# A change to a kernel

A Trainium2 kernel in Tile for eight cores. Each change is traced through the code before it is run; then its result is given, and at the end why.

## The inputs

From the reference program:

~~~python
kernel_name = 'mk_flamingo_gated_d2_seqx_r4_cd4c29'
~~~

The reference program's inputs, by name, type and shape, before any split over the cores:

~~~text
x: bfloat16 [1, 2048, 256]
ctx_1024: bfloat16 [1, 1601, 256]
g_xattn: bfloat16 [2]
g_ffn: bfloat16 [2]
L0_xattn_Wq: bfloat16 [256, 256]
L0_xattn_bq: bfloat16 [256]
L0_xattn_Wkv: bfloat16 [256, 512]
L0_xattn_bkv: bfloat16 [512]
L0_xattn_Wo: bfloat16 [256, 256]
L0_xattn_bo: bfloat16 [256]
L0_ffn_weight: bfloat16 [256, 256]
L0_ffn_bias: bfloat16 [256]
L1_xattn_w_q: bfloat16 [256, 1024]
L1_xattn_w_k: bfloat16 [256, 1024]
L1_xattn_w_v: bfloat16 [256, 1024]
L1_xattn_w_o: bfloat16 [1024, 256]
L1_ffn_router_w: bfloat16 [8, 256]
L1_ffn_w1: bfloat16 [8, 256, 512]
L1_ffn_w2: bfloat16 [8, 512, 256]
~~~

## The kernel

This version passes the check below.

~~~python
import math
import ml_dtypes
import numpy as np
import concourse.bass as bass
from concourse import mybir
BF = mybir.dt.bfloat16
F32 = mybir.dt.float32
ACTF = mybir.ActivationFunctionType
ALU = mybir.AluOpType
AX = mybir.AxisListType
GROUPS = [list(range(8))]
NK = 1601
NKT = 13
NKP = 1664
LAST = NK - 12 * 128
EIGHT = ("core_a", "core_b", "hbm")
def input_shard_spec():
    return {
        "L1_xattn_w_k": (None, EIGHT),
        "L1_xattn_w_v": (None, EIGHT),
    }
def _b(a):
    return np.asarray(a, np.float32).astype(ml_dtypes.bfloat16)
def _pieces(v, n):
    out, rest = [], np.asarray(v, np.float64)
    for _ in range(n):
        p = _b(rest).astype(np.float64)
        out.append(p)
        rest = rest - p
    return out
def _tables():
    slopes = np.asarray([2.0 ** (-8.0 * (h + 1) / 16) for h in range(16)], np.float32)
    s1, s2 = _pieces(slopes, 2)
    ident = np.eye(128)
    u = np.zeros((128, 4, 4, 16))
    mask = np.zeros((128, 4))
    for r in range(4):
        mask[16 * r : 16 * r + 16, r] = 0.25
    for h in range(16):
        g, r = divmod(h, 4)
        for ll in range(16):
            u[ll, g, r, ll] = s1[h]
            u[16 + ll, g, r, ll] = s2[h]
    kaug = np.zeros((64, NKP))
    j = np.arange(NK)
    hi, lo = (j // 128) * 128, j % 128
    kaug[0, :NK] = kaug[1, :NK] = hi
    kaug[2, :NK] = kaug[3, :NK] = lo
    kaug[4:7, :NK] = 1.0
    iota8 = np.tile(np.arange(8.0), (128, 1))
    static = np.concatenate([ident, u.reshape(128, 256), iota8, mask], axis=1)
    qaug = np.zeros((8, 64, 2, 2, 4, 4, 128))
    dper = np.zeros((8, 128, 128))
    l = np.arange(256)
    jl = np.arange(128)
    for c in range(8):
        ic = np.maximum(8 * l + c - 447, 0).astype(np.float64)
        for h in range(16):
            g, r = divmod(h, 4)
            a = _pieces((s1[h] + s2[h]) * ic, 3)
            rows = [np.full(256, -s1[h]), np.full(256, -s2[h])] * 2 + a
            for i, v in enumerate(rows):
                v = v.reshape(2, 128)
                qaug[c, i, 0, :, g, r] = v
                qaug[c, i, 1, :, g, r] = -v
        for ll in range(16):
            dper[c, ll] = dper[c, 16 + ll] = 2.0 * np.minimum(jl - 8 * ll - c - 1, 0)
    return _b(static), _b(kaug), _b(qaug), _b(dper)
S_ID, S_U, S_IO, S_MK, S_W = 0, 128, 384, 392, 396
def _units():
    order = [(0, 0), (1, 0), (0, 3), (0, 1), (0, 2), (1, 3), (1, 1), (1, 2)]
    quads = [(0, t, g, kt) for t, g in order for kt in range(NKT)]
    pairs = [(1, t, p, kt) for t in range(2) for p in range(8) for kt in range(NKT)]
    return [quads[u : u + 2] for u in range(0, len(quads), 2)] + [pairs[u : u + 4] for u in range(0, len(pairs), 4)]
STEP = 1
def kernel(tc, ins, outs):
    nc = tc.nc
    pe, dve, act, pool, sp = nc.tensor, nc.vector, nc.scalar, nc.gpsimd, nc.sync
    static, kaug_np, qaug_np, d_np = _tables()
    c_static = nc.inline_tensor(static, name="c_static")
    c_kaug = nc.inline_tensor(kaug_np, name="c_kaug")
    c_qaug = nc.inline_tensor(qaug_np, name="c_qaug")
    c_d = nc.inline_tensor(d_np, name="c_d")
    x_d, ctx_d, out_d = ins["x"], ins["ctx_1024"], outs[0]
    pid = nc.scalar.partition_id()
    from contextlib import ExitStack
    with ExitStack() as es:
        cp = es.enter_context(tc.sbuf_pool(name="const", bufs=1))
        wk = es.enter_context(tc.sbuf_pool(name="work", bufs=2))
        pp = es.enter_context(tc.sbuf_pool(name="probs", bufs=4))
        ups = es.enter_context(tc.psum_pool(name="units", bufs=3))
        mps = es.enter_context(tc.psum_pool(name="misc", bufs=1))
        acp = es.enter_context(tc.psum_pool(name="accs", bufs=1))
        def T(shape, dt, name, pool_=cp, **kw):
            return pool_.tile(shape, dt, name=name, **kw)
        def M(name, dt=F32):
            return mps.tile([128, 512 if dt == F32 else 1024], dt, name=name, tag="m")
        early = [True]
        def U(name, dt=F32):
            return ups.tile([128, 2, 512 if dt == F32 else 1024], dt, name=name, tag="u")
        def BG(dt=F32):
            return U("bg", dt)[:, 0, :] if early[0] else M("bg", dt)
        def warm(dst, n, w=512, start=True):
            for _ in range(n):
                pe.matmul(
                    dst, zz[:, 0:128], zz[:, 0:w], start=start, stop=True, skip_group_check=True
                )
        cst = T([128, S_W], BF, "cst")
        ctx = cp.tile([128, NKT, 256], BF, name="ctx", tag="ctxy")
        xb = T([128, 2, 256], BF, "xb")
        xv = x_d[0].rearrange("(t p c) d -> p t c d", p=128, c=8)
        dtab = T([128, 128], BF, "dtab")
        qd = cp.tile([128, 2, 2, 4, 4, 128], BF, name="qd", tag="w2")
        k0 = cp.tile([128, 4, NKP], BF, name="k0", tag="k0h")
        zz = T([128, 512], BF, "zz")
        dve.memset(zz[:].bitcast(F32), 0.0)
        def wtile(name, ko, n):
            return T([128, ko, n], BF, "w_" + name)
        def wload(t_, name, eng):
            return eng.dma_start(out=t_[:], in_=ins[name][:, :].rearrange("(k p) n -> p k n", p=128))
        latest, mid_exp = [None], [None]
        def after(inst):
            if latest[0] is not None:
                tc.add_manual_dep(
                    inst if isinstance(inst, mybir.Instruction) else inst.ins, latest[0],
                    mybir.DependencyInfo(mybir.DependencyClass.Sync, mybir.DependencyReason.DATA),
                    reason="paced by the attention units",
                )
            return inst
        wkv = wtile("kv", 2, 512)
        wq = wtile("q", 2, 256)
        bqs = T([1, 256], BF, "bqs")
        gts = T([128, 4], BF, "gts")
        dve.memset(gts[:], 0.0)
        tg0 = T([128, 4], F32, "tg0")
        def ctx_load(a, b):
            sp.dma_start(out=ctx[:, a:b, :], in_=ctx_d[0, 128 * a : 128 * b, :].rearrange("(k p) d -> p k d", p=128))
        wkv_d = ins["L0_xattn_Wkv"].rearrange("(k p) n -> p k n", p=128)
        qa_d = c_qaug[bass.ds(pid, 1)].rearrange("o i s t g r l -> (o i) s t g (r l)")
        ctx_load(0, 4)
        act.dma_start(out=xb[:, 0, :], in_=xv[:, 0, bass.ds(pid, 1), :].rearrange("p o d -> p (o d)"))
        sp.dma_start(out=cst[:], in_=c_static[:, :])
        sp.dma_start(out=wkv[:, :, 0:256], in_=wkv_d[:, :, 0:256])
        wload(wq, "L0_xattn_Wq", sp)
        act.activation(tg0[:], gts[:], ACTF.Exp)
        act.dma_start(out=dtab[:], in_=c_d[bass.ds(pid, 1)].rearrange("o p f -> p (o f)"))
        act.dma_start(out=qd[64:128, :, 0, 0].rearrange("p s r l -> p s (r l)"), in_=qa_d[:, :, 0, 0])
        pool.dma_start(out=bqs[:], in_=ins["L0_xattn_bq"].rearrange("(o d) -> o d", o=1))
        pool.dma_start(out=k0[64:128, 0, :], in_=c_kaug[:, :])
        ctx_load(4, 8)
        sp.dma_start(out=wkv[:, :, 256:512], in_=wkv_d[:, :, 256:512])
        ctx_load(8, 12)
        sp.dma_start(out=ctx[0:LAST, 12, :], in_=ctx_d[0, 1536:NK, :])
        ident = cst[:, S_ID : S_ID + 128]
        utab = cst[:, S_U : S_U + 256].rearrange("p (g r l) -> p g r l", g=4, r=4)
        mask = cst[0:64, S_MK : S_MK + 4]
        iota8 = cst[:, S_IO : S_IO + 8]
        bias = T([1, 512], BF, "bias")
        onesr = T([1, 128], BF, "onesr")
        dve.memset(onesr[:], 1.0)
        mhalf = T([128, 1], F32, "mhalf")
        rcs = T([128, 4, 16], F32, "rcs")
        ones = T([128, 1], BF, "ones")
        dve.memset(ones[:], 1.0)
        flag = T([1, 1], mybir.dt.int32, "flag")
        dve.memset(mhalf[:], -0.5)
        B_O, B_F = 0, 256
        bos = T([1, 512], BF, "bos")
        ctxT = T([128, 2, NKP], BF, "ctxT")
        pool.memset(ctxT[:, :, NK:NKP], 0.0)
        v0 = T([128, NKT, 16, 17], BF, "v0")
        pool.memset(v0[:, :, :, 16:17], 1.0)
        wkl, wvl = wtile("k1", 2, 128), wtile("v1", 2, 128)
        wo0, wf = wtile("o0", 2, 256), wtile("f", 2, 256)
        wq1, wo1 = wtile("q1", 2, 1024), wtile("o1", 8, 256)
        bv = T([128, 2], BF, "bv")
        rwb = T([8, 256], BF, "rwb")
        w1 = cp.tile([128, 8, 2, 512], BF, name="w1", tag="w1")
        w2 = None
        tg = T([128, 4], F32, "tg")
        def aug_loads(gs, ts):
            for g in gs:
                sp.dma_start(out=k0[64:128, g, :], in_=c_kaug[:, :])
            for t in ts:
                for sg in range(2):
                    act.dma_start(
                        out=qd[64:128, sg, t].rearrange("p g r l -> p (g r l)"),
                        in_=qa_d[:, sg, t].rearrange("i g f -> i (g f)"),
                    )
        def late_loads():
            for g in (3, 1, 2):
                sp.dma_start(out=k0[64:128, g, :], in_=c_kaug[:, :])
            wload(wkl, "L1_xattn_w_k", sp)
            wload(wvl, "L1_xattn_w_v", sp)
            sp.dma_start(out=bos[:, 0:256], in_=ins["L0_xattn_bo"].rearrange("(o d) -> o d", o=1))
            sp.dma_start(out=bos[:, 256:512], in_=ins["L0_ffn_bias"].rearrange("(o d) -> o d", o=1))
            sp.dma_start(out=bv[:], in_=ins["L0_xattn_bkv"][256:512].rearrange("(k p) -> p k", p=128))
            sp.dma_start(out=gts[:, 0:2], in_=ins["g_xattn"][:].partition_broadcast(128))
            sp.dma_start(out=gts[:, 2:4], in_=ins["g_ffn"][:].partition_broadcast(128))
            wload(wo0, "L0_xattn_Wo", sp)
            sp.dma_start(out=rwb[:], in_=ins["L1_ffn_router_w"][:, :])
            wload(wq1, "L1_xattn_w_q", sp)
            wload(wo1, "L1_xattn_w_o", sp)
        def load_w1():
            after(sp.dma_start(out=w1[:], in_=ins["L1_ffn_w1"].rearrange("e (k p) f -> p e k f", p=128)))
        def load_w2():
            nonlocal w2
            w2 = cp.tile([128, 8, 4, 256], BF, name="w2", tag="w2")
            sp.dma_start(out=w2[:], in_=ins["L1_ffn_w2"].rearrange("e (k p) f -> p e k f", p=128))
        def bias0():
            pool.tensor_copy(bias[0:1, B_F : B_F + 256], bos[:, 256:512])
            psb = BG()
            for k in range(2):
                pe.matmul(psb[0:1, 0:256], bv[:, k : k + 1], wo0[:, k, :], start=k == 0, stop=k == 1)
            dve.tensor_tensor(bias[0:1, B_O : B_O + 256], psb[0:1, 0:256], bos[:, 0:256], ALU.add)
            act.activation(tg[:], gts[:], ACTF.Tanh)
        def ctx_chunk(c):
            kts = range(4 * c, min(4 * c + 4, NKT))
            w = sum(128 if k < 12 else LAST for k in kts)
            split = c == 0
            if not split:
                ps = BG(BF)
            for d in range(2):
                o = 0 if split else 512 * d
                if split:
                    ps = BG(BF)
                for i, k in enumerate(kts):
                    n = 128 if k < 12 else LAST
                    pe.transpose(ps[:, o + i * 128 : o + i * 128 + n], ctx[0:n, k, d * 128 : d * 128 + 128], ident[0:n, 0:n])
                if split:
                    (dve.tensor_copy if d == 0 else act.copy)(ctxT[:, d, 0:w], ps[:, 0:w])
            if not split:
                act.copy(ctxT[:, :, c * 512 : c * 512 + w], ps[:].rearrange("p (d w) -> p d w", d=2)[:, :, 0:w])
        def k0_packed(c):
            ps = BG()
            w = min(512, NKP - 512 * c)
            cols = slice(512 * c, 512 * c + w)
            for k in range(2):
                pe.matmul(ps[:, 0:w], wkv[:, k, 64:192], ctxT[:, k, cols], start=k == 0, stop=k == 1)
            dve.tensor_copy(kst[:, cols], ps[:, 0:w])
            if c % 2:
                cols = slice(512 * (c - 1), 512 * c + w)
                for i in range(2):
                    sp.dma_start(out=k0[0:64, 1 + i, cols], in_=kst[64 * i : 64 * i + 64, cols])
        def evac(dst, src, on_act):
            (act.copy if on_act else dve.tensor_copy)(dst, src)
        def k0_chunk(g, c, on_act=False):
            ps = BG()
            w = min(512, NKP - 512 * c)
            cols = slice(512 * c, 512 * c + w)
            for k in range(2):
                pe.matmul(
                    ps[0:64, 0:w], wkv[:, k, 64 * g : 64 * g + 64], ctxT[:, k, cols], start=k == 0, stop=k == 1
                )
            evac(k0[0:64, g, cols], ps[0:64, 0:w], on_act)
        def v0_chunk(i, on_act=False):
            kts = range(2 * i, min(2 * i + 2, NKT))
            ps = BG()
            for n, kt in enumerate(kts):
                for k in range(2):
                    pe.matmul(
                        ps[:, 256 * n : 256 * n + 256], ctxT[:, k, 128 * kt : 128 * kt + 128], wkv[:, k, 256:512],
                        start=k == 0, stop=k == 1,
                    )
            n = len(kts)
            evac(
                v0[:, 2 * i : 2 * i + n, :, 0:16],
                ps[:, 0 : 256 * n].rearrange("p (n h d) -> p n h d", n=n, h=16),
                on_act,
            )
        def rstd_of(mv, name):
            ve = wk.tile([128, 1], F32, name=name + "ve")
            dve.tensor_scalar(ve[:], mv[:, 1:2], 1e-5, None, ALU.add)
            rs = wk.tile([128, 1], F32, name=name + "rs")
            pool.tensor_tensor(rs[:], ve[:], mhalf[:], ALU.pow)
            return rs
        def ln_stats(x_ap, name):
            st = wk.tile([128, 6], F32, name=name + "st")
            after(dve.bn_stats(st[:], x_ap))
            mv = wk.tile([128, 2], F32, name=name + "mv")
            dve.bn_aggr(mv[:], st[:])
            return mv, rstd_of(mv, name)
        def ln_apply(x_ap, ms, name, dt=BF):
            xn = wk.tile([128, 256], dt, name=name + "xn")
            dve.tensor_scalar(xn[:], x_ap, ms[0][:, 0:1], ms[1][:], ALU.subtract, ALU.mult)
            return xn
        def transposed(src, n, name, ps=None, out=None, i0=0):
            if out is None:
                out = wk.tile([128, n, 128], BF, name=name)
            if ps is None:
                ps = M(name + "p", BF)
            for i in range(n):
                pe.transpose(ps[:, 128 * i : 128 * i + 128], src[:, 128 * (i0 + i) : 128 * (i0 + i) + 128], ident)
            dve.tensor_copy(out[:, i0 : i0 + n, :], ps[:, 0 : 128 * n].rearrange("p (n w) -> p n w", n=n))
            return out
        def keep(gen, box):
            box.append((yield from gen))
        def run(gen):
            for _ in gen:
                pass
        X = [T([128, 256], F32, f"x_{t}") for t in range(2)]
        def q0_group(ps, xT, t, g):
            o = ps[0:64, 0:128]
            cols = slice(64 * g, 64 * g + 64)
            for k in range(2):
                pe.matmul(o, wq[:, k, cols], xT[:, k, :], start=k == 0, stop=False)
            pe.matmul(o, bqs[:, cols], onesr[:], start=False, stop=True)
            dst = qd[0:64, 0, t, g]
            dve.tensor_tensor(
                dst, o.unsqueeze(1).to_broadcast([64, 4, 128]), mask.unsqueeze(2).to_broadcast([64, 4, 128]), ALU.mult
            )
            dve.tensor_copy(qd[0:64, 1, t, g], dst)
        def q0_proj(t):
            ms = ln_stats(xb[:, t, :], "l0")
            yield 1
            xn = ln_apply(xb[:, t, :], ms, "l0")
            yield 1
            xT = transposed(xn, 2, f"xT0{t}")
            yield 1
            for g in (0, 3, 1, 2):
                q0_group(M("q0p"), xT, t, g)
                yield 1
        def score0(t, g, kt, dst):
            l0, l1 = 128 * t, 128 * t + 128
            x0, x1 = 16 * kt + 56, 16 * kt + 72
            cx0, cx1 = max(x0, l0), min(x1, l1)
            ops = []
            lhs = k0[:, g, 128 * kt : 128 * kt + 128]
            re = min(max(x1, l0), l1)
            if re > l0:
                ops.append((lhs, qd[:, 0, t, g, :, 0 : re - l0], l0, re))
            if re < l1:
                ops.append((lhs, qd[:, 1, t, g, :, re - l0 :], re, l1))
            if cx1 > cx0:
                ops.append((dtab, utab[:, g, :, cx0 - x0 : cx1 - x0], cx0, cx1))
            for i, (a, b, s, e) in enumerate(ops):
                pe.matmul(
                    dst[:, :, s - l0 : e - l0], a, b, start=i == 0, stop=i == len(ops) - 1,
                    skip_group_check=len(ops) > 1,
                )
        def score1(t, p, kt, dst):
            pe.matmul(dst, k1[:, p, 128 * kt : 128 * kt + 128], q1d[t][:, p], start=True, stop=True)
        def attend(tasks):
            accs = {}
            def pv(h):
                unit, pt, width = h
                flat = pt[:].rearrange("p b w -> p (b w)")
                while unit:
                    layer, t, p, kt = unit.pop(0)
                    s = width - len(unit) - 1
                    nh, dh = (4, 16) if layer == 0 else (2, 64)
                    dd = dh + 1
                    if kt == 0:
                        accs[0] = acp.tile([128, 512], F32, name="acc", tag="acc")[:, 0 : nh * dd]
                    rows = 128 if kt < 12 else LAST
                    for b in range(nh):
                        v = v0[0:rows, kt, nh * p + b, :] if layer == 0 else v1[0:rows, p, kt, b, :]
                        c = 128 * (nh * s + b)
                        pe.matmul(
                            accs[0][:, dd * b : dd * b + dd],
                            flat[0:rows, c : c + 128],
                            v,
                            start=kt == 0 and b == 0,
                            stop=kt == NKT - 1,
                            skip_group_check=True,
                        )
                    if kt == NKT - 1:
                        av = accs[0].rearrange("p (b d) -> p b d", b=nh)
                        rc = rcs[:, 2 * layer + t, nh * p : nh * p + nh].unsqueeze(2)
                        dve.reciprocal(rc, av[:, :, dh:dd])
                        dve.tensor_tensor(
                            OO[layer][t][:, nh * p : nh * p + nh, :], av[:, :, 0:dh], rc.to_broadcast([128, nh, dh]), ALU.mult
                        )
                        return False
                return True
            bg, chains = [], []
            def chain_step():
                if chains and next(chains[0], 0) == 0:
                    chains.pop(0)
            def fill(i):
                unit = units[i]
                ps = U("un")
                flat = ps[:].rearrange("p b w -> p (b w)")
                n = 1024 * len(unit) // (4 if unit[0][0] else 2)
                for s, (layer, t, p, kt) in enumerate(unit):
                    if layer == 0:
                        score0(t, p, kt, flat[:, 512 * s : 512 * s + 512].rearrange("p (r l) -> p r l", r=4))
                    else:
                        score1(t, p, kt, flat[:, 256 * s : 256 * s + 256].rearrange("p (r l) -> p r l", r=2))
                pt = pp.tile([128, 2, 512], BF, name="pt", tag="pt")
                latest[0] = act.activation(pt[:].rearrange("p b w -> p (b w)")[:, 0:n], flat[:, 0:n], ACTF.Exp).ins.name
                held.append((list(unit), pt, len(unit)))
                if i == 84:
                    mid_exp[0] = latest[0]
            held = []
            units = _units()
            i = 0
            while i < len(units):
                step = STEP if i >= 6 else 1
                early[0] = i < 7
                n0 = len(held)
                for j in range(i, min(i + step, len(units))):
                    fill(j)
                    for f in tasks.get(("mid", j), []):
                        f()
                    bg += tasks.get(("bg", j), [])
                    if ("chain", j) in tasks:
                        chains.append(tasks["chain", j])
                extra = []
                if bg:
                    extra.append(bg.pop(0))
                if chains:
                    extra.append(chain_step)
                if bg and step == 2:
                    extra.append(bg.pop(0))
                if chains and step == 2:
                    extra.append(chain_step)
                if i < 6:
                    n0 = max(0, len(held) - (3 if i < 4 else 2))
                while n0:
                    if pv(held[0]):
                        held.pop(0)
                        n0 -= 1
                    if extra:
                        extra.pop(0)()
                for f in extra:
                    f()
                i += step
            for h in held:
                while not pv(h):
                    pass
            assert not bg and not chains
        def guard_flag():
            ok = wk.tile([128, 64], F32, name="ok")
            r = rcs[:].rearrange("p a h -> p (a h)")
            dve.tensor_scalar(ok[:], r, 1e18, None, ALU.is_le)
            dve.scalar_tensor_tensor(ok[:], r, 1e-24, ok[:], ALU.is_ge, ALU.mult)
            okm = wk.tile([128, 1], BF, name="okm")
            dve.tensor_reduce(okm[:], ok[:], AX.X, ALU.min)
            ps = M("okp")
            pe.matmul(ps[0:1, 0:1], okm[:], ones[:], start=True, stop=True)
            dve.tensor_scalar(flag[:], ps[0:1, 0:1], 127.5, None, ALU.is_lt)
        def safe_attention(layer, t, O):
            dd = 17 if layer == 0 else 65
            dh = dd - 1
            for h in range(16):
                S = cp.tile([128, NKP], F32, name="S", tag="w1")
                p, b = divmod(h, 2)
                for lo, hi in ((0, 1024), (1024, NK)):
                    if layer == 0:
                        g, r = divmod(h, 4)
                        qs = [qd[:, 0, t, g, r, :], qd[:, 1, t, g, r, :]]
                        kk = k0[:, g, :]
                    else:
                        qs, kk = [q1d[t][:, p, b, :]], k1[:, p, :]
                    for n, q in enumerate(qs):
                        ps = U("un")
                        for i in range(2):
                            c0, c1 = lo + 512 * i, min(lo + 512 * i + 512, hi)
                            pe.matmul(ps[:, i, 0 : c1 - c0], q, kk[:, c0:c1], start=True, stop=True)
                        flat = ps[:].rearrange("p b w -> p (b w)")[:, 0 : hi - lo]
                        if n == 0:
                            dve.tensor_copy(S[:, lo:hi], flat)
                        else:
                            dve.tensor_tensor(S[:, lo:hi], flat, S[:, lo:hi], ALU.min)
                nm = wk.tile([128, 1], F32, name="nm")
                dve.tensor_reduce(nm[:], S[:, 0:NK], AX.X, ALU.max, negate=True)
                acc = M("acc")
                for i, (lo, hi) in enumerate(((0, 1024), (1024, NK))):
                    P = pp.tile([128, 2, 512], BF, name="pt", tag="pt")
                    Pf = P[:].rearrange("p b w -> p (b w)")
                    act.activation(Pf[:, 0 : hi - lo], S[:, lo:hi], ACTF.Exp, bias=nm[:, 0:1])
                    ps = U("un", BF)
                    PT = pp.tile([128, 2, 512], BF, name="pt", tag="pt")
                    kts = range(8 * i, min(8 * i + 8, NKT))
                    for kt in kts:
                        n = 128 if kt < 12 else LAST
                        c = 128 * (kt - 8 * i)
                        pe.transpose(ps[0:n, 0, c : c + 128], Pf[:, c : c + n], ident)
                    PTf = PT[:].rearrange("p b w -> p (b w)")
                    full = 1024 if i == 0 else 512
                    dve.tensor_copy(PTf[:, 0:full], ps[:, 0, 0:full])
                    if i == 1:
                        dve.tensor_copy(PTf[0:LAST, 512:640], ps[0:LAST, 0, 512:640])
                    for kt in kts:
                        n = 128 if kt < 12 else LAST
                        c = 128 * (kt - 8 * i)
                        v = v0[0:n, kt, h, :] if layer == 0 else v1[0:n, p, kt, b, :]
                        pe.matmul(acc[:, 0:dd], PTf[0:n, c : c + 128], v, start=kt == 0, stop=kt == NKT - 1)
                rc = wk.tile([128, 1], F32, name="src")
                dve.reciprocal(rc[:], acc[:, dh:dd])
                dve.tensor_scalar(O[:, h, :], acc[:, 0:dh], rc[:, 0:1], None, ALU.mult)
        def safe_path():
            nonlocal k0, w1, w2, qd
            latest[0] = None
            k0 = cp.tile([128, 4, NKP], BF, name="k0", tag="k0h")
            qd = cp.tile([128, 2, 2, 4, 4, 128], BF, name="qd", tag="w2")
            aug_loads(range(4), (0, 1))
            for g in range(4):
                for c in range(4):
                    k0_chunk(g, c)
            for t in range(2):
                run(q0_proj(t))
                safe_attention(0, t, O0[t])
                run(out_proj0(t, O0[t]))
                run(ffn0(t))
                run(q1_proj(t))
                safe_attention(1, t, O1[t])
                run(out_proj1(t, O1[t]))
            w1 = cp.tile([128, 8, 2, 512], BF, name="w1", tag="w1")
            sp.dma_start(out=w1[:], in_=ins["L1_ffn_w1"].rearrange("e (k p) f -> p e k f", p=128))
            load_w2()
            for t in range(2):
                box = []
                run(keep(route(t), box))
                xT, lg = box[0]
                we = gates(lg)
                for e in range(8):
                    ph = M("upa")
                    up(e, xT, ph)
                    hT = pp.tile([128, 2, 512], BF, name="pt", tag="pt")
                    act.activation(hT[:, e % 2, :], ph[:], ACTF.Gelu)
                    down(t, e, hT, we)
        def out_proj0(t, O):
            oT = transposed(O[:].rearrange("p h d -> p (h d)"), 2, "oT0")
            yield 1
            ps = M("o0p")
            for k in range(2):
                pe.matmul(ps[:, 0:256], oT[:, k, :], wo0[:, k, :], start=k == 0, stop=False)
            pe.matmul(ps[:, 0:256], onesr[:], bias[:, B_O : B_O + 256], start=False, stop=True)
            dve.scalar_tensor_tensor(X[t][:], ps[:, 0:256], tg[:, 0:1], xb[:, t, :], ALU.mult, ALU.add)
        def mx(src, n, name):
            f = 256 * n
            nb = 8 * n
            am = wk.tile([128, nb], F32, name=name + "am")
            s3 = src.rearrange("p (b k) -> p b k", k=32)
            dve.tensor_reduce(am[:], s3, AX.X, ALU.max, apply_absolute_value=True)
            sc = wk.tile([128, nb], F32, name=name + "sc")
            dve.tensor_scalar(sc[:], am[:], 1.0 / 7.5, 1e-30, ALU.mult, ALU.max)
            iv = wk.tile([128, nb], F32, name=name + "iv")
            dve.reciprocal(iv[:], sc[:])
            v = wk.tile([128, f], F32, name=name + "v")
            v3 = v[:].rearrange("p (b k) -> p b k", k=32)
            dve.tensor_tensor(v3, s3, iv[:].unsqueeze(2).to_broadcast([128, nb, 32]), ALU.mult)
            m2 = wk.tile([128, f], F32, name=name + "m2")
            I32 = mybir.dt.int32
            dve.tensor_scalar(m2[:].bitcast(I32), v[:].bitcast(I32), 0x7F800000, None, ALU.bitwise_and)
            dve.tensor_scalar(m2[:], m2[:], 1.0, 1.5 * 2.0**20, ALU.max, ALU.mult)
            dve.scalar_tensor_tensor(v[:], v[:], -(2.0**-20), m2[:], ALU.add, ALU.add)
            yield 1
            dve.tensor_tensor(v[:], v[:], m2[:], ALU.subtract)
            o = wk.tile([128, f], BF, name=name + "o")
            dve.tensor_tensor(
                o[:].rearrange("p (b k) -> p b k", k=32), v3, sc[:].unsqueeze(2).to_broadcast([128, nb, 32]), ALU.mult
            )
            return o
        wdT = T([128, 2, 256], BF, "wdT")
        def ffn_weight():
            wd = []
            for o in range(2):
                wd.append((yield from mx(wf[:, o, :], 1, "mx")))
                yield 1
            ps = M("wdp", BF)
            for o in range(2):
                for i in range(2):
                    pe.transpose(
                        ps[:, 256 * i + 128 * o : 256 * i + 128 * o + 128],
                        wd[o][:, 128 * i : 128 * i + 128],
                        ident,
                    )
            dve.tensor_copy(wdT[:], ps[:, 0:512].rearrange("p (i o) -> p i o", i=2))
        def ffn0(t):
            ms = ln_stats(X[t][:], "l1")
            yield 1
            xn = ln_apply(X[t][:], ms, "l1", F32)
            xd = yield from mx(xn[:], 1, "mx")
            yield 1
            xT = transposed(xd, 2, "xT1")
            yield 1
            ps = M("f0p")
            for k in range(2):
                pe.matmul(ps[:, 0:256], xT[:, k, :], wdT[:, k, :], start=k == 0, stop=False)
            pe.matmul(ps[:, 0:256], onesr[:], bias[:, B_F : B_F + 256], start=False, stop=True)
            dve.scalar_tensor_tensor(X[t][:], ps[:, 0:256], tg[:, 2:3], X[t][:], ALU.mult, ALU.add)
        q1d = [T([128, 8, 2, 128], BF, f"q1d{t}") for t in range(2)]
        def q1_zero(t):
            after(pool.memset(q1d[t][0:64, :, 1, :], 0.0))
            after(pool.memset(q1d[t][64:128, :, 0, :], 0.0))
        def q1_proj(t):
            ms = ln_stats(X[t][:], "l2")
            yield 1
            xn = ln_apply(X[t][:], ms, "l2")
            yield 1
            xT = transposed(xn, 2, "xT2")
            yield 1
            for half in range(2):
                ps = M("q1p")
                for i in range(4):
                    p = 4 * half + i
                    for k in range(2):
                        pe.matmul(
                            ps[:, 128 * i : 128 * i + 128], wq1[:, k, 128 * p : 128 * p + 128], xT[:, k, :],
                            start=k == 0, stop=k == 1,
                        )
                for b in range(2):
                    rows = slice(64 * b, 64 * b + 64)
                    dve.tensor_scalar(
                        q1d[t][rows, 4 * half : 4 * half + 4, b, :],
                        ps[rows, :].rearrange("p (i l) -> p i l", i=4), 0.125, None, ALU.mult,
                    )
                if half == 0:
                    yield 1
        def out_proj1(t, O):
            oT = transposed(O[:].rearrange("p h d -> p (h d)"), 8, "oT1")
            yield 1
            ps = M("o1p")
            for k in range(8):
                pe.matmul(ps[:, 0:256], oT[:, k, :], wo1[:, k, :], start=k == 0, stop=k == 7)
            dve.scalar_tensor_tensor(X[t][:], ps[:, 0:256], tg[:, 1:2], X[t][:], ALU.mult, ALU.add)
        rwT = T([128, 2, 8], BF, "rwT")
        def router_weight():
            ps = M("rwp", BF)
            for k in range(2):
                pe.transpose(ps[:, 16 * k : 16 * k + 8], rwb[:, 128 * k : 128 * k + 128], ident[0:8, 0:8])
            dve.tensor_copy(rwT[:], ps[:, 0:32].rearrange("p (k e) -> p k e", k=2)[:, :, 0:8])
        y = [T([128, 256], BF, f"y_{t}") for t in range(2)]
        hpre = cp.tile([128, 8, 512], BF, name="hpre", tag="k0h")
        def route(t):
            ms = ln_stats(X[t][:], "l3")
            yield 1
            xn = ln_apply(X[t][:], ms, "l3")
            yield 1
            xT = transposed(xn, 2, "xT3")
            yield 1
            return xT, router(xT)
        def router(xT):
            ps = M("lgp")
            for k in range(2):
                pe.matmul(ps[:, 0:8], xT[:, k, :], rwT[:, k, :], start=k == 0, stop=k == 1)
            lg = wk.tile([128, 8], F32, name="lg")
            dve.tensor_copy(lg[:], ps[:, 0:8])
            return lg
        def gates(lg):
            mx8 = wk.tile([128, 8], F32, name="mx8")
            ix8 = wk.tile([128, 8], mybir.dt.uint32, name="ix8")
            dve.max_with_indices(mx8[:], ix8[:], lg[:])
            ixf = wk.tile([128, 2], F32, name="ixf")
            dve.tensor_copy(ixf[:], ix8[:, 0:2])
            df = wk.tile([128, 1], F32, name="df")
            dve.tensor_tensor(df[:], mx8[:, 0:1], mx8[:, 1:2], ALU.subtract)
            th = wk.tile([128, 1], F32, name="th")
            act.activation(th[:], df[:], ACTF.Tanh, scale=0.5)
            ww = wk.tile([128, 2], F32, name="ww")
            dve.tensor_scalar(ww[:, 0:1], th[:], 0.5, 0.5, ALU.mult, ALU.add)
            dve.tensor_scalar(ww[:, 1:2], th[:], -0.5, 0.5, ALU.mult, ALU.add)
            dve.tensor_scalar(ww[:], ww[:], tg[:, 3:4], None, ALU.mult)
            wa = wk.tile([128, 8], F32, name="wa")
            dve.tensor_scalar(wa[:], iota8, ixf[:, 0:1], ww[:, 0:1], ALU.is_equal, ALU.mult)
            we = wk.tile([128, 8], F32, name="we")
            dve.tensor_scalar(we[:], iota8, ixf[:, 1:2], ww[:, 1:2], ALU.is_equal, ALU.mult)
            dve.tensor_tensor(we[:], we[:], wa[:], ALU.add)
            return we
        def up(e, xT, dst):
            for f in range(4):
                for k in range(2):
                    pe.matmul(
                        dst[:, 128 * f : 128 * f + 128], w1[:, e, k, 128 * f : 128 * f + 128], xT[:, k, :],
                        start=k == 0, stop=k == 1,
                    )
        def down(t, e, hT, we):
            pw = M("w2p") if e % 2 else acp.tile([128, 512], F32, name="acc", tag="acc")
            for f in range(4):
                pe.matmul(pw[:, 0:256], hT[:, e % 2, 128 * f : 128 * f + 128], w2[:, e, f, :], start=f == 0, stop=f == 3)
            dst = X[t][:] if e < 7 else y[t][:]
            dve.scalar_tensor_tensor(dst, pw[:, 0:256], we[:, e : e + 1], X[t][:], ALU.mult, ALU.add)
        k1 = T([128, 8, NKP], BF, "k1")
        v1 = T([128, 8, NKT, 2, 65], BF, "v1")
        kst = cp.tile([128, NKP], BF, name="kst", tag="k1m")
        k1m = [None]
        v1m = T([128, NKT, 2, 65], BF, "v1m")
        def k1_part(c):
            if c == 0:
                pool.memset(v1m[:, :, :, 64:65], 1.0)
                k1m[0] = cp.tile([128, NKP], BF, name="k1m", tag="k1m")
            ps = BG()
            a, b = 512 * c, min(512 * c + 512, NKP)
            for k in range(2):
                pe.matmul(ps[:, 0 : b - a], wkl[:, k, :], ctxT[:, k, a:b], start=k == 0, stop=k == 1)
            dve.tensor_copy(k1m[0][:, a:b], ps[:, 0 : b - a])
        def v1_part(i):
            kts = range(4 * i, min(4 * i + 4, NKT))
            ps = BG()
            for n, kt in enumerate(kts):
                for k in range(2):
                    pe.matmul(
                        ps[:, 128 * n : 128 * n + 128], ctxT[:, k, 128 * kt : 128 * kt + 128], wvl[:, k, :],
                        start=k == 0, stop=k == 1,
                    )
            n = len(kts)
            dve.tensor_copy(
                v1m[:, 4 * i : 4 * i + n, :, 0:64],
                ps[:, 0 : 128 * n].rearrange("p (i b d) -> p i b d", b=2, d=64),
            )
        def exchange():
            with tc.collective(replica_groups=GROUPS, shared_outs=[k1[:], v1[:]], sems=2) as cc:
                i0 = cc.remote_dma_broadcast_einops(k1[:], k1m[0][:], remote_sem=cc.sems[0], repeat="R p f -> S p R f")
                v1f = v1[:].rearrange("p r k b d -> p r (k b d)")
                i1 = cc.remote_dma_broadcast_einops(
                    v1f, v1m[:].rearrange("p k b d -> p (k b d)"), remote_sem=cc.sems[1], repeat="R p f -> S p R f"
                )
                cc.wait_inc(cc.sems[0], i0, acquire=[k1[:]])
                cc.wait_inc(cc.sems[1], i1, acquire=[v1[:]])
        O0 = [T([128, 16, 16], BF, f"O0{t}") for t in range(2)]
        O1 = [T([128, 16, 64], BF, f"O1{t}") for t in range(2)]
        OO = [O0, O1]
        ET = mybir.EngineType
        with tc.manual_schedule(engines={ET.Activation}):
            wm = U("wm")
            warm(wm[:, 0, :], 5)
            st0 = wk.tile([128, 6], F32, name="l0st")
            dve.bn_stats(st0[:], xb[:, 0, :])
            mv0 = wk.tile([128, 2], F32, name="l0mv")
            dve.bn_aggr(mv0[:], st0[:])
            ms = (mv0, rstd_of(mv0, "l0"))
            ctx_chunk(0)
            warm(wm[:, 0, :], 2)
            act.dma_start(out=xb[:, 1, :], in_=xv[:, 1, bass.ds(pid, 1), :].rearrange("p o d -> p (o d)"))
            act.dma_start(out=qd[64:128, :, 0, 1:4].rearrange("p s g r l -> p s (g r l)"), in_=qa_d[:, :, 0, 1:4].rearrange("i s g f -> i s (g f)"))
            act.dma_start(out=qd[64:128, :, 1].rearrange("p s g r l -> p s (g r l)"), in_=qa_d[:, :, 1].rearrange("i s g f -> i s (g f)"))
            k0_chunk(0, 0, True)
            xT0 = transposed(ln_apply(xb[:, 0, :], ms, "l0"), 2, "xT00")
            ctx_chunk(1)
            q0_group(M("q0p"), xT0, 0, 0)
            late_loads()
            st = {}
            def moe_a():
                st["xT"], st["lg"] = yield from route(0)
                yield 1
                st["we"] = gates(st["lg"])
                for e in range(8):
                    ph = M("upa")
                    up(e, st["xT"], ph)
                    dve.tensor_copy(hpre[:, e, :], ph[:])
                    yield 1
            def chain(*gens):
                for g in gens:
                    yield from g
            nop = lambda: None
            K = lambda c: (lambda: k0_chunk(0, c))
            V = lambda i, a=False: (lambda: v0_chunk(i, a))
            Q = lambda c: (lambda: k0_packed(c))
            K3 = lambda c: (lambda: k0_chunk(3, c))
            KV = lambda i: [lambda: k1_part(i), lambda: v1_part(i)]
            G = lambda g: (lambda: q0_group(M("q0p"), xT0, 0, g))
            C = lambda c: (lambda: ctx_chunk(c))
            tasks = {
                ("mid", 0): [K(1), V(0, True)],
                ("mid", 1): [C(2), V(1)],
                ("mid", 2): [K(2), V(2, True)],
                ("mid", 3): [C(3), V(3)],
                ("mid", 4): [K(3), V(4, True)],
                ("mid", 5): [V(5)],
                ("mid", 6): [V(6)],
                ("chain", 2): q0_proj(1),
                ("bg", 5): [Q(0), Q(1), Q(2), Q(3), G(3)] + [K3(c) for c in range(4)] + [G(1)]
                + [f for i in range(4) for f in KV(i)][:4] + [G(2)]
                + [f for i in range(4) for f in KV(i)][4:] + [exchange, bias0, router_weight],
                ("mid", 16): [lambda: after(wload(wf, "L0_ffn_weight", sp))],
                ("mid", 28): [lambda: q1_zero(0), lambda: q1_zero(1)],
                ("chain", 26): ffn_weight(),
                ("chain", 35): chain(out_proj0(0, O0[0]), ffn0(0), q1_proj(0)),
                ("bg", 53): [load_w1, load_w2],
                ("chain", 54): chain(out_proj0(1, O0[1]), ffn0(1), q1_proj(1)),
                ("chain", 80): chain(out_proj1(0, O1[0]), moe_a()),
            }
            attend(tasks)
            we_a = st["we"]
            ha = []
            for j in range(4):
                hT = pp.tile([128, 2, 512], BF, name="pt", tag="pt")
                act.activation(hT[:], hpre[:, 2 * j : 2 * j + 2, :], ACTF.Gelu)
                ha.append(hT)
            guard_flag()
            run(out_proj1(1, O1[1]))
            ms = ln_stats(X[1][:], "l3")
            for e in range(4):
                down(0, e, ha[e // 2], we_a)
            xn = ln_apply(X[1][:], ms, "l3")
            xT = transposed(xn, 2, "xT3")
            hb = []
            def up_b(j):
                ph = U("upb")
                for e in (2 * j, 2 * j + 1):
                    up(e, xT, ph[:, e % 2, :])
                hT = pp.tile([128, 2, 512], BF, name="pt", tag="pt")
                act.activation(hT[:], ph[:], ACTF.Gelu)
                hb.append(hT)
            lg = router(xT)
            we = gates(lg)
            up_b(0)
            for e in (4, 5):
                down(0, e, ha[e // 2], we_a)
            up_b(1)
            for e in (6, 7):
                down(0, e, ha[e // 2], we_a)
            for e in range(8):
                if e in (0, 2):
                    up_b(e // 2 + 2)
                down(1, e, hb[e // 2], we)
            bad = nc.values_load(flag[:], min_val=0, max_val=1)
            with tc.If(bad > 0, preferred_fallthrough_block=False):
                safe_path()
            yy = cp.tile([128, 2, 8, 256], BF, name="yall", tag="ctxy")
            yall = [yy[:, t] for t in range(2)]
            with tc.collective(replica_groups=GROUPS, shared_outs=yall, sems=2) as cc:
                latest[0] = mid_exp[0]
                for one in cc.barrier_signals:
                    after(one)
                for t in range(2):
                    inc = cc.remote_dma_broadcast_einops(yall[t], y[t][:], remote_sem=cc.sems[t], repeat="R p f -> S p R f")
                    cc.wait_inc(cc.sems[t], inc, acquire=[yall[t]])
            for t in range(2):
                sp.dma_start(
                    out=out_d[0, 1024 * t : 1024 * t + 1024, :].rearrange("(p r) d -> p r d", r=8), in_=yall[t]
                )
~~~

## The check

Each version is built for the chip and then run in the instruction-level simulator with its race detector on. The run must end, and the outputs must be finite and agree with the reference within bounds. A version can fail by a data race, a semaphore race, a deadlock, NaN or inf, wrong values, a read of memory that it has not written, or a refusal by the build. The simulator fills memory that was never written with NaN and refuses most reads of bytes that still belong to an earlier tile. Tile gives a tile its slot at its first write; tiles of one tag take their slots in the order in which the code first writes them, while other ready work may be reordered; a deadlock over slots is found when the kernel is built.

## Change 1, to the kernel above

~~~diff
--- before.py
+++ after.py
@@ -339,7 +339,13 @@
                     skip_group_check=len(ops) > 1,
                 )
         def score1(t, p, kt, dst):
-            pe.matmul(dst, k1[:, p, 128 * kt : 128 * kt + 128], q1d[t][:, p], start=True, stop=True)
+            cols = slice(128 * kt, 128 * kt + 128)
+            if (13 * p + kt) % 2:
+                pe.matmul(dst, k1[:, p, cols], q1d[t][:, p], start=True, stop=True)
+                return
+            for b in range(2):
+                rows = slice(64 * b, 64 * b + 64)
+                pe.matmul(dst[:, b], k1[rows, p, cols], q1d[t][rows, p, b], start=True, stop=True)
         def attend(tasks):
             accs = {}
             def pv(h):
~~~

### Trace

1. The diff has one hunk, in `score1`. When `(13 * p + kt) % 2` is odd, the old matmul stays: 128 contraction rows of `k1`, moving `q1d[t][:, p]` (2 x 128 columns) into `dst`. When it is even, two matmuls run, on partitions 0:64 and 64:128 of `k1` and `q1d`, into `dst[:, 0]` and `dst[:, 1]`. Touched: the PSUM tag "u" tiles, `k1` and `q1d`. No semaphore, tag or allocation changes.

2. Shapes. `k1[rows, p, cols]` is [64, 128] and `q1d[t][rows, p, b]` is [64, 128], starting at the same partition, 0 or 64. `dst` is `flat[:, 256 * s : 256 * s + 256]` viewed as r=2, l=128, so `dst[:, b]` is [128, 128] fp32, 512 bytes per partition. Row starts 0 and 64 are legal tile positions, and the output begins at partition 0. Nothing here is refused on shape.

3. Are the values still right? `q1_zero` clears `q1d[t][0:64, :, 1, :]` and `q1d[t][64:128, :, 0, :]`, and `q1_proj` writes rows `64 * b` onward at index `b`. The dropped contraction halves were multiplied by zeros. Each half matmul reads exactly the block that `q1_proj` writes, so the arithmetic is the same and no unwritten byte is read. That suspicion closes.

4. Which trips split? For p=0, kt=0 the index is 0: split. At kt=1 it is full, and at kt=12 split. For p=1, kt=0 the index is 13: full. A middle trip p=4, kt=6 gives 58: split. The last, p=7, kt=12, gives 103: full. Pairs follow p then kt, so splits alternate; each four-pair unit has s=0 and s=2 split, s=1 and s=3 full, since a unit starts at an even index (104 pairs per t is a multiple of 4).

5. Banks. The tile `[128, 2, 512]` fp32 covers two 2 KiB banks. For s=0, b=0 writes columns 0:128 and b=1 columns 128:256, both in the first bank. For s=2 they are columns 512:640 and 640:768, both in the second. All outputs cover partitions 0 to 127, so both halves use all four quadrants of the same bank.

6. Do start flags hurt? The second `start=True` clears the bank's written bits, not its data. Every score here is a single matmul with start and stop and nothing accumulates afterwards, so the cleared bits change no sum.

7. Can the two halves run at once? b=0 uses array rows 0:64 and b=1 rows 64:128, so the row groups are disjoint. The Trainium skill's TensorE page says that LDWEIGHTS for a non-conflicting row group is pulled ahead and that matmuls on distinct row tiles run concurrently, a few nanoseconds apart. Their completion in program order does not keep their writes from overlapping: each streams 128 columns, so the second is writing while the first still is.

8. Is anything ordering them? Both are `pe.matmul` on one queue, with no instruction of another engine and no wait between them. They touch disjoint columns of one tile, so there is no data dependency. Tile gives two TensorE instructions queue order only, and its bank protection excludes row tiles. The Trainium skill's PSUM page says that different row tiles may not access one PSUM bank at the same time, that software must synchronise them, and that two such writes into one bank and quadrant raise `PSUM_COLLISION`, measured at 4 or more fp32 columns. Here there are 128 columns.

9. Does the neighbouring full matmul separate them? It follows b=1 at s=1 and needs all rows, so it conflicts with both halves' row groups; it is not between b=0 and b=1. The `pv` matmuls come after `fill`, and none is issued inside `score1`. Nothing separates the pair.

10. Readers: `act.activation(... ACTF.Exp)` reads the unit after all its matmuls through the tile dependency, and pool tag "u" rotation is unchanged. No slot cycle arises, and the collectives are not altered.

11. Weighing: values, flags, slots and reads hold. The remaining fault is the unordered pair of row-tile writes into one bank, met at the first layer-1 unit (unit 52) and in every later one. The forecast is a PSUM bank conflict; the remaining doubt is whether the simulator's timing model overlaps the two matmuls.

Verdict before the run: it fails with a data race (chance of passing: 25 in 100).

### Result

The version failed with a data race.

~~~text
concourse.bass_interp.WorkerRaceCondition: Worker process crashed during simulation: 1 (exit code 1), 3 (exit code 1), 5 (exit code 1), 8 (exit code 1)
Worker 1 raised bass_rust.PsumBankConflict: PSUM bank conflict (core 0): PE WRITE(un_1402) and the earlier PE WRITE(un_1402) both use PSUM bank 4, partitions 0-31, and nothing orders them: the earlier instruction is PE instruction #1580 and engine PE is only synchronized with PE instructions through #1508. PSUM collision: two Tensor Engine matmuls from different row tiles (stationary operands at SBUF partitions 0 and 64, tiling mode 64x128) write the same PSUM bank quadrant (partitions 0-127 and 0-127) without ordering. The PE array runs different row tiles of one tiling mode concurrently; on  [cut]
Prior Instruction I-1403 :  PE Matmult out=[dt.float32@un_1402_set:[[1024, 128], [1, 128]]] in=[dt.bfloat16@q1d0_169_set:[[2048, 64], [1, 128]], dt.bfloat16@k1_175_set:[[13312, 64], [1, 128]]] start_tensor_calc=True stop_tensor_calc=True tile_size=(64, 128) tile_position=(0, 0) ldweights=False  layer=timed_kernel
Current Instruction I-1404 :  PE Matmult out=[dt.float32@un_1402_set+128:[[1024, 128], [1, 128]]] in=[dt.bfloat16@q1d0_169_set+131200:[[2048, 64], [1, 128]], dt.bfloat16@k1_175_set+851968:[[13312, 64], [1, 128]]] start_tensor_calc=True stop_tensor_calc=True tile_size=(64, 128) tile_position=(64, 0) ldweights=False  layer=timed_kernel
Prior Instruction Traceback:
File "kernel.py", line 782, in kernel
attend(tasks)
File "kernel.py", line 409, in attend
fill(j)
File "kernel.py", line 395, in fill
score1(t, p, kt, flat[:, 256 * s : 256 * s + 256].rearrange("p (r l) -> p r l", r=2))
File "kernel.py", line 348, in score1
pe.matmul(dst[:, b], k1
~~~

## Trying a fix

Step 8 found it: `un_1402` is the unit tile, and I-1403 and I-1404 are the b=0 and b=1 matmuls at tile positions (0, 0) and (64, 0), 128 columns apart in bank 4. Each row tile needs its own bank of the unit tile, and `pv` must follow that layout.

~~~diff
--- before.py
+++ after.py
@@ -362,5 +362,10 @@
                     for b in range(nh):
                         v = v0[0:rows, kt, nh * p + b, :] if layer == 0 else v1[0:rows, p, kt, b, :]
-                        c = 128 * (nh * s + b)
+                        if layer == 0:
+                            c = 128 * (nh * s + b)
+                        elif s % 2:
+                            c = 512 * (s // 2) + 256 + 128 * b
+                        else:
+                            c = 512 * b + 64 * s
                         pe.matmul(
                             accs[0][:, dd * b : dd * b + dd],
@@ -393,5 +398,9 @@
                         score0(t, p, kt, flat[:, 512 * s : 512 * s + 512].rearrange("p (r l) -> p r l", r=4))
                     else:
-                        score1(t, p, kt, flat[:, 256 * s : 256 * s + 256].rearrange("p (r l) -> p r l", r=2))
+                        if s % 2:
+                            dst = ps[:, s // 2, 256:512].rearrange("p (r l) -> p r l", r=2)
+                        else:
+                            dst = ps[:, :, 64 * s : 64 * s + 128]
+                        score1(t, p, kt, dst)
                 pt = pp.tile([128, 2, 512], BF, name="pt", tag="pt")
                 latest[0] = act.activation(pt[:].rearrange("p b w -> p (b w)")[:, 0:n], flat[:, 0:n], ACTF.Exp).ins.name
~~~

Split pairs have s=0 or 2: b=0 always goes to the first bank and b=1 to the second. Full pairs, s=1 or 3, fill 256:512 or 768:1024, each inside one bank. All eight 128-column blocks are written once, and `Exp` keeps the layout for `pv`. The new risk is a wrong column map or another ordering rule between full and half matmuls; the counts check out and no PSUM is added. Chance of passing: 91 in 100.

The patched version passed the check.

The pass confirms that giving each row tile its own bank of the unit tile removes the reported conflict, and that the column map in `pv` matches the one in `fill`. It was not run on a chip. The patch cures the fault: every split pair stays split, and no wait, tile or PSUM space is added. The two edits belong together, since `pv` must read the columns that `fill` wrote.

## Why change 1 failed

The deciding rule is on the Trainium skill's PSUM page, and the message applies it: different row tiles of one tiling mode may not write one bank quadrant unordered. That page measured error 1004 on trn2 at 4 or more columns, so a chip would be harmed too.

Before the change, one 128-row matmul wrote both blocks of a pair. There was no second row tile, so queue order was enough.

The trace in hindsight. Steps 7 and 8 decided it: the halves use disjoint row groups, queue order is all they get, and both write one bank. The fault shows at the first layer-1 score block (104 quads in twos make 52 units, so index 52). Step 11's doubt, whether the simulator would overlap the two, is settled: it reported the missing order. Step 3's arithmetic is borne out by the patched version, which keeps the half matmuls and agrees with the reference.

To carry over. When a matmul is split along its contraction rows into row tiles, check which PSUM bank and quadrants each half writes. Disjoint columns of one bank are not enough, because queue order does not separate different row tiles of one tiling mode.
